# A change to a kernel

A Trainium2 kernel in raw Bass. Each change is traced through the code before it is run; then its result is given, and at the end why.

## The inputs

From the reference program:

~~~python
kernel_name = 'mk_pixart_resid_d4_seqx_r8_c10e00'
~~~

The reference program's inputs, by name, type and shape:

~~~text
x: float32 [64, 64, 128]
ctx_1024: float32 [64, 64, 128]
condB_tau: float32 [64]
fside_BxS2_0: float32 [64, 64]
condB_pt: float32 [64]
_lenS2: int32 [64]
L0_xcond_Wq: float32 [128, 128]
L0_xcond_bq: float32 [128]
L0_xcond_Wk: float32 [128, 128]
L0_xcond_bk: float32 [128]
L0_xcond_Wv: float32 [128, 128]
L0_xcond_bv: float32 [128]
L0_xcond_Wo: float32 [128, 128]
L0_xcond_bo: float32 [128]
L0_ffn_g_info: float32 [12, 2, 128]
L0_ffn_W_qkv: float32 [128, 384]
L0_ffn_W_proj: float32 [128, 128]
L0_ffn_b_proj: float32 [128]
L1_xcond_Wq: float32 [128, 128]
L1_xcond_bq: float32 [128]
L1_xcond_Wk: float32 [128, 128]
L1_xcond_bk: float32 [128]
L1_xcond_Wv: float32 [128, 128]
L1_xcond_bv: float32 [128]
L1_xcond_Wo: float32 [128, 128]
L1_xcond_bo: float32 [128]
L1_ffn_Wg: float32 [128, 8]
L1_ffn_We: float32 [128, 128]
L1_ffn_be: float32 [128]
L2_xcond_W_a: float32 [128, 128]
L2_xcond_W_c: float32 [128, 256]
L2_ffn_gate_w: float32 [128, 8]
L2_ffn_sh_gate: float32 [128, 256]
L2_ffn_sh_up: float32 [128, 256]
L2_ffn_sh_down: float32 [256, 128]
L2_ffn_rt_gate: float32 [8, 128, 256]
L2_ffn_rt_up: float32 [8, 128, 256]
L2_ffn_rt_down: float32 [8, 256, 128]
L3_xcond_Wq: float32 [128, 128]
L3_xcond_bq: float32 [128]
L3_xcond_Wk: float32 [128, 128]
L3_xcond_bk: float32 [128]
L3_xcond_Wv: float32 [128, 128]
L3_xcond_bv: float32 [128]
L3_xcond_Wo: float32 [128, 128]
L3_xcond_bo: float32 [128]
L3_ffn_Wr: float32 [8, 128]
L3_ffn_br: float32 [8]
L3_ffn_W1: float32 [8, 512, 128]
L3_ffn_b1: float32 [8, 512]
L3_ffn_W2: float32 [8, 128, 512]
L3_ffn_b2: float32 [8, 128]
~~~

## The kernel

This version passes the check below. Parts that the changes do not touch are left out, as marked.

~~~python
from contextlib import ExitStack
import numpy as np
import concourse.bass as bass
from concourse import mybir
from concourse.alu_op_type import AluOpType as ALU
ACT = mybir.ActivationFunctionType
AX = mybir.AxisListType
F32 = mybir.dt.float32
BF16 = mybir.dt.bfloat16
I32 = mybir.dt.int32
U32 = mybir.dt.uint32
B, S, D = 64, 64, 128
H, E = 16, 8
G = H // 2
TOK = B * S
TILES = TOK // 128
CHUNK = 512
CHUNKS = TOK // CHUNK
# ... lines 19 to 28 left out
UNIT = 4
UNITS = B // UNIT
RG = 4
HPR = H // RG
CST = [("ident", 128), ("v_mask", 16), ("add_left", 128), ("head4", HPR), ("heads_pad", 48),
       ("heads_rep", 128), ("mean_h", 8), ("first_w", NE), ("not_first", 256), ("upto", 128), ("below", 128),
       ("not_first8", 64), ("region", 64), ("idx_row", 64),
       ("idx_col", 1), ("half_f", 128), ("slot_no", SLOTS), ("row_no", TILES), ("spare_row", SLOTS)]
CST_AT = {}
CST_COLS = 0
# ... lines 39 to 41 left out
def constants():
# ... lines 43 to 46 left out
    parts = {
# ... lines 48 to 55 left out
        "not_first": np.tile(np.arange(TILES) > 0, NE)[None, :] + 0 * p[:, None],
# ... lines 57 to 64 left out
        "row_no": 128 * (SLOTS + np.arange(TILES))[None, :] + p[:, None],
        "spare_row": 128 * np.arange(SLOTS)[None, :] + p[:, None],
    }
    return np.concatenate([parts[n] for n, _ in CST], axis=1).astype(np.float32)
# ... lines 69 to 83 left out
def build(nc, a, out):
    ctx = ExitStack()
    with ctx:
# ... lines 87 to 90 left out
        def sem(name):
            return ctx.enter_context(nc.semaphore(name))
        X = sb("X", [128, TILES, D])
        ctxT = sb("ctxT", [128, TOK])
        QT = sb("QT", [128, TILES * (D + 2)])
        ROW = [D + 2, D + 1]
        rows_of_x = [QT[:, 0:TILES * w].rearrange("p (t d) -> p t d", d=w) for w in ROW]
# ... lines 98 to 101 left out
        cst = sb("cst", [128, CST_COLS])
        def const(name, rows=128):
            return cst[0:rows, CST_AT[name]:CST_AT[name] + dict(CST)[name]]
# ... lines 105 to 133 left out
        stats = sb("stats", [128, TILES, 6])
        lnw = sb("lnw", [128, 6, TILES])
        rstd = sb("rstd", [128, TILES])
        nmr = sb("nmr", [128, TILES])
# ... lines 138 to 151 left out
        rt = sb("rt", [128, 4, NE, TILES])
# ... lines 153 to 158 left out
        logit = sb("logit", [128, NE, TILES])
        oh = sb("oh", [128, NE, TILES])
# ... lines 161 to 173 left out
        gate = sb("gate", [128, 4, TILES])
# ... lines 175 to 177 left out
        be = sb("be", [128, D])
# ... lines 179 to 185 left out
        gcols = sb("gcols", [128, 2, TILES])
# ... lines 187 to 194 left out
        dest = sb("dest", [128, TILES], U32)
# ... lines 196 to 214 left out
        XS_ROWS = NE * TOK + (SLOTS - TILES) * 128
# ... lines 216 to 221 left out
        psS = [ps_sc[:, 512 * i:512 * i + 512] for i in range(2)]
        psP = [ps_sc[:, 1024 + 512 * i:1536 + 512 * i] for i in range(2)]
        psO = [ps_pt[:, 512 * i:512 * i + 512] for i in range(2)]
# ... lines 225 to 248 left out
        q_ready = sem("q_ready")
        k_ready = sem("k_ready")
# ... lines 251 to 255 left out
        bo_ready = sem("bo_ready")
        scores_ready = sem("scores_ready")
        max_ready = sem("max_ready")
        shifted = sem("shifted")
# ... lines 260 to 291 left out
        a_ready = sem("a_ready")
# ... lines 293 to 309 left out
        group_scan = sem("group_scan")
        group_rank = sem("group_rank")
        placed = sem("placed")
        counted = sem("counted")
        score_act = sem("score_act")
        scattered = sem("scattered")
        experts_loaded = sem("experts_loaded")
        tiles_loaded = [sem(f"tiles_loaded{i}") for i in range(2)]
        rows_out = [sem(f"rows_out{i}") for i in range(2)]
        rows_back = [sem(f"rows_back{i}") for i in range(4)]
        numbered = sem("numbered")
        row_nos = sem("row_nos")
# ... lines 322 to 342 left out
        GROUPS = CHUNKS // 2
        GROUP_STEPS = 7
        by_group = lambda x: x[:, :, :].rearrange("p e t -> p (e t)").rearrange("p (q e t) -> p q e t", q=GROUPS, e=NE)
# ... lines 346 to 367 left out
        reg_masked = sem("reg_masked")
        reg_kept = sem("reg_kept")
        REG_STEPS = B // 4
        UPD_OF = [0, 1, 2, 6]
        units_before = [UNITS * l for l in range(5)]
# ... lines 373 to 381 left out
        def _(sp):
            sp.dma_start(ctxT[:, 0:1024], a["ctxT"][:, 0:1024]).then_inc(ctx_first, 16)
            sp.dma_start(cst[:, :], a["cst"]).then_inc(cst_loaded, 16)
# ... lines 385 to 404 left out
            for h in range(2):
                sp.dma_start(gcols[64 * h:64 * h + 64, 0, :], a["pt2"][h:h + 1, :].broadcast_to([64, TILES])).then_inc(l2_loaded, 16)
# ... lines 407 to 409 left out
            def zero_rows(m):
                sp.wait_ge(zero_ready, 1)
                zeros = slots[:, :, :].rearrange("p s e -> p (s e)")[:, 0:2 * ROW[m]]
                n = XS_ROWS // 256
                sp.dma_start(xs_dram[m].rearrange("(t p r) d -> p t (r d)", p=128, r=2),
                             zeros.unsqueeze(1).broadcast_to([128, n, 2 * ROW[m]])).then_inc(zeroed, 16)
# ... lines 416 to 420 left out
                        at = 32 * r + 3 * h + j
                        sp.dma_start(delta_r[at:at + 1, :].rearrange("o (p k) -> o p k", k=S),
                                     dlb[32 * h:32 * h + 32, j, :]).then_inc(rows_moved, 16)
# ... lines 424 to 430 stand in the diff
                for h in range(3):
                    src = clsb[:, h // 2, :].rearrange("c (p h k) -> c p h k", h=2, k=S)[:, :, h % 2, :]
                    sp.dma_start(class_r[32 * r + h:32 * r + h + 1, :].rearrange("o (c p k) -> o c p k", c=CHUNKS, k=S),
                                 src).then_inc(class_moved, 16)
# ... lines 435 to 441 stand in the diff
                sp.dma_start(maskR[j:j + 1, :].rearrange("o (t j k) -> o t j k", j=2, k=S)[:, :, j, :],
                             wmaskb_by_tile[j]).then_inc(win_rows, 16)
            sp.wait_ge(scores_ready, units_before[3])
            sp.dma_start(QT[:, 0:TOK].rearrange("p (t d) -> p t d", d=D),
                         a["ctx_1024"].rearrange("b s d -> (b s) d").rearrange("(t p) d -> p t d", p=128)).then_inc(ctx2_loaded, 16)
            def mixture(m):
# ... lines 448 to 474 left out
                sp.wait_ge(scattered, 16 * TILES * (m + 1))
# ... lines 476 to 493 left out
            for q in range(4):
                sp.wait_ge(x_updated, TILES * 7 + 8 * q + 8)
# ... lines 496 to 498 left out
        def _(pool):
# ... lines 500 to 508 left out
                pool.wait_ge(consts_ready, 3 + 2 * i)
                pool.memset(v_groups[rows, :, 1 - i, :], 0.0).then_inc(consts_ready, 1)
                pool.memset(v_groups[rows, :, i, E], 1.0).then_inc(consts_ready, 1)
            pool.wait_ge(consts_ready, 7)
# ... lines 513 to 523 stand in the diff
                        pool.tensor_tensor(
# ... lines 525 to 533 stand in the diff
                    pool.wait_ge(q_ready, CHUNKS + c + 1)
                    q = QT[:, CHUNK * c:CHUNK * c + CHUNK]
                    pool.tensor_tensor(sq[c], q, q, ALU.mult).then_inc(squared, 1)
# ... lines 537 to 544 left out
            def registers():
# ... lines 546 to 562 left out
                unrolled(REG_STEPS, 1, step)
            attention(0)
            classes()
            registers()
            attention(1)
            attention(2)
# ... lines 569 to 573 left out
            pool.tensor_tensor(rows, rows, gcols[:, 1, :].unsqueeze(2).broadcast_to([128, TILES, D]), ALU.mult).then_inc(gauss_ready, 1)
            def keep_xt(k, turn, u, live):
                wait_reuse(pool, c_in_psum, k - 1)
                pool.wait_ge(xt_ready, CHUNKS * 4 + k + 1)
                pool.sem_inc(slot_free, 1)
                pool.tensor_copy(xt2[u], xts[u][:, :]).then_inc(x2_copied, 1)
            pipeline(pool, CHUNKS, 2, 0, keep_xt)
            def mixture(m):
# ... lines 582 to 589 left out
                for q in range(GROUPS):
                    pool.wait_ge(placed, GROUPS * m + q + 1)
                    if m == 0:
                        pool.wait_ge(scored, 2 * q + 2)
                    for t in range(8 * q, 8 * q + 8):
                        pool.indirect_dma_start(xs_dram[m][:, :], bass.IndirectOffsetOnAxis(dest[:, t:t + 1], 0),
                                                rows_of_x[m][:, t, :], None).then_inc(scattered, 16)
                def put_back(k, turn, u, live):
                    if u % 4 == 0:
                        pool.wait_ge(row_nos, before // 4 + 2 * turn + u // 4 + 1)
                    pool.wait_ge(e_y, before + k + 1)
                    pool.sem_inc(slot_free, 1)
                    pool.indirect_dma_start(ys_dram[:, :], bass.IndirectOffsetOnAxis(to_row[u // 4][:, u % 4:u % 4 + 1], 0),
# ... lines 603 to 614 left out
            attention(3)
            mixture(1)
        @block.vector
        def _(v):
# ... lines 619 to 634 left out
            def windows():
                v.wait_ge(cst_loaded, CST_DMAS * 16)
                v.wait_ge(l2_loaded, 80)
                v.tensor_scalar(winb[:, 2:3], winb[:, 0:1], -WINDOW, 0.0, ALU.add, ALU.max).then_inc(win_step, 1)
                v.tensor_scalar(winb[:, 3:4], winb[:, 0:1], WINDOW, None, ALU.add).then_inc(win_step, 1)
                v.tensor_copy(winb[:, 1:2], leni[:, :]).then_inc(win_step, 1)
                v.wait_ge(win_step, 3)
                v.tensor_tensor(winb[:, 3:4], winb[:, 3:4], winb[:, 1:2], ALU.min).then_inc(win_step, 1)
                v.tensor_scalar(wmask[:, 0, :], idx_row[0:64, :], winb[:, 2:3], -BIG, ALU.is_lt, ALU.mult).then_inc(win_step, 1)
                v.wait_ge(win_step, 5)
                v.tensor_scalar(wmask[:, 1, :], idx_row[0:64, :], winb[:, 3:4], -BIG, ALU.is_gt, ALU.mult).then_inc(win_step, 1)
                v.wait_ge(win_step, 6)
                v.tensor_tensor(wmaskb[:, :], wmask[:, 0, :], wmask[:, 1, :], ALU.min).then_inc(win_step, 1)
                v.tensor_scalar(gcols[:, 1, :], gcols[:, 0, :], idx_col, None, ALU.subtract).then_inc(gcol_step, 1)
                v.wait_ge(gcol_step, 1)
                v.tensor_tensor(gcols[:, 1, :], gcols[:, 1, :], gcols[:, 1, :], ALU.mult).then_inc(gcol_step, 1)
            def guides():
                v.wait_ge(g_loaded, 16)
                v.tensor_scalar(guide_pad, heads_pad, gcol[:, 0:1], None, ALU.mult).then_inc(sim_step, 1)
                v.tensor_tensor(gcol[:, 1:2], gcol[:, 0:1], gcol[:, 0:1], ALU.mult).then_inc(sim_step, 1)
            def tile_stats(ln, t):
                if ln == 0:
                    v.wait_ge(x_loaded, 64)
                else:
                    v.wait_ge(x_updated, TILES * (ln - 1) + t + 1)
                v.bn_stats(stats[:, bass.ds(t, 1), :].rearrange("p o c -> p (o c)"),
                           X[:, bass.ds(t, 1), :].rearrange("p o d -> p (o d)")).then_inc(stats_ready, 1)
            def norms(l):
                nonlocal n_ln
                v.wait_ge(stats_ready, TILES * (l + 1))
# ... lines 665 to 697 left out
            def take_values(l, c, slot):
                v.wait_ge(v_proj, CHUNKS * l + c + 1)
                v.tensor_copy(v_groups[0:64, bass.ds(c * CHUNKS * G, CHUNKS * G), 0, 0:E],
                              psO[slot][0:64, :].rearrange("p (g d) -> p g d", d=E)).then_inc(v_ready, 1)
# ... lines 702 to 710 left out
            def prepare(l, ln, tau):
                def step(k, turn, u, live):
# ... lines 713 to 718 left out
                    if live(2):
# ... lines 720 to 722 left out
                        v.scalar_tensor_tensor(
                            QT[:, bass.ds(c * CHUNK, CHUNK)].rearrange("p (b s) -> p b s", b=BPC),
                            psS[r][:, :].rearrange("p (b s) -> p b s", b=BPC), bqkv[:, l, 0:1],
                            tau[:, bass.ds(c * BPC, BPC)].unsqueeze(2).broadcast_to([128, BPC, S]),
                            ALU.add, ALU.mult).then_inc(q_ready, 1)
# ... lines 728 to 730 left out
            def attention(l):
                wb = units_before[l]
                masked = l == 1
                def scores(u):
                    n = wb + u
# ... lines 736 to 741 left out
                    if masked and u >= 2:
                        mix_registers(u - 2)
                    wait_reuse(v, p_turned, 4 * (n - 1))
                    for t in range(2):
                        g = slice(HPR * t, HPR * t + HPR)
                        v.wait_ge(max_ready, 2 * n + t + 1)
                        v.tensor_tensor(pr[:, t], sc[:, :, g], mx4[:, :, g].unsqueeze(3).broadcast_to([128, RG, HPR, S]),
                                        ALU.subtract).then_inc(shifted, 1)
                def values(u):
                    n = wb + u
# ... lines 752 to 758 left out
                def mix_registers(u):
                    of_reg = ots[:, :].rearrange("p (b s) -> p b s", s=S)[:, :, 0:REG]
                    v.wait_ge(o_evac, wb + u + 1)
                    v.scalar_tensor_tensor(of_reg, of_reg, 0.5, reg_out[:, UNIT * u:UNIT * u + UNIT, :],
                                           ALU.mult, ALU.add).then_inc(ots_mixed, 1)
                def update(u):
                    n = wb + u
                    t = 2 * u
                    v.wait_ge(y_ready, n + 1)
                    v.wait_ge(bo_added, TILES * l + t + 2)
                    xt = X[:, t:t + 2, :]
                    v.tensor_tensor(xt, psY[:, 0:256].rearrange("p (t d) -> p t d", d=D), xt, ALU.add).then_inc(x_updated, 2)
                def finish_registers():
                    v.wait_ge(reg_kept, REG_STEPS)
# ... lines 773 to 775 left out
                                    reg_all[:, :, 1, :], ALU.mult).then_inc(reg_ready, 1)
                    v.wait_ge(reg_ready, 1)
                for u in range(UNITS + 3):
                    if u < UNITS:
# ... lines 780 to 785 stand in the diff
                        values(u - 1)
                    if 2 <= u <= UNITS + 1:
                        update(u - 2)
# ... lines 789 to 791 left out
            def classes():
# ... lines 793 to 796 left out
                v.tensor_scalar(n2[0][:, :], psS[0][:, :], n2g[:, 0:1], None, ALU.mult).then_inc(sim_act, 1)
# ... lines 798 to 805 left out
                v.tensor_tensor(y, psS[1][:, :], y, ALU.mult).then_inc(sim_newton, 1)
# ... lines 807 to 827 left out
            def registers():
                kept = [xts[i][:, 0:8 * REG_ROWS] for i in range(2)]
                def step(k, turn, u, live):
                    s = u
                    if live(0):
                        sc = psS[s][:, 0:4 * S].rearrange("p (b s) -> p b s", b=4)
# ... lines 834 to 841 left out
                    if live(2):
# ... lines 843 to 845 left out
                        v.tensor_tensor(kept[s].rearrange(by_head, i=HPR, q=REG), psO[s][:, 0:8 * REG_ROWS].rearrange(by_head, i=HPR, q=REG),
                                        head4.unsqueeze(1).unsqueeze(3).broadcast_to([128, 8, HPR, REG]),
                                        ALU.mult).then_inc(reg_masked, 1)
                        v.wait_ge(reg_masked, k - 1)
                        v.tensor_reduce(reg_all[:, k - 2].rearrange("p j (b q) -> p (j b) q", q=REG),
                                        kept[s].rearrange("p (x i q) -> p x q i", i=HPR, q=REG), AX.X, ALU.add).then_inc(reg_kept, 1)
                unrolled(REG_STEPS, 2, step)
            def prepare_own():
                def step(k, turn, u, live):
# ... lines 855 to 857 left out
                    if live(1):
                        r = (u + 1) % 2
                        v.wait_ge(q_proj, CHUNKS + k)
                        v.tensor_scalar(QT[:, bass.ds((k - 1) * CHUNK, CHUNK)], psS[r][:, :], bqkv[:, 1, 0:1],
                                        float(E) ** -0.5, ALU.add, ALU.mult).then_inc(q_ready, 1)
                pipeline(v, CHUNKS, 2, 1, step)
            keys(0)
            v.wait_ge(w_loaded, W_DMAS * 16)
            v.wait_ge(bias_through, 1)
            v.tensor_tensor(bo[:, :, :].rearrange("p l d -> p (l d)"), psY[:, :],
# ... lines 868 to 875 stand in the diff
            classes()
            registers()
            attention(1)
# ... lines 879 to 881 left out
            attention(2)
# ... lines 883 to 885 left out
            def routing():
                n = 0
                by_tile = lambda x: x.rearrange("p e t -> p t e")
                best = lambda j: gate[:, j, :].unsqueeze(1).broadcast_to([128, NE, TILES])
# ... lines 890 to 894 left out
                v.scalar_tensor_tensor(rt[:, 1, :, :], rt[:, 0, :, :], 0.0, first_w.unsqueeze(2).broadcast_to([128, NE, TILES]),
# ... lines 896 to 901 left out
                v.tensor_copy(rt[:, 2, :, :], psO[0][:, 0:256].rearrange("p (e t) -> p e t", e=NE)).then_inc(route_step, 1)
# ... lines 903 to 908 left out
                v.tensor_tensor(flat(3), flat(3), psO[1][:, 0:256], ALU.add).then_inc(route_step, 1)
                v.wait_ge(route_step, n + 9)
            def mixture1():
                norms(3)
                def step(k, turn, u, live):
# ... lines 914 to 917 left out
                    if live(2):
                        r = u
                        v.wait_ge(route_pe, k - 1)
                        for h, ps in enumerate((psS[r], psO[r])):
# ... lines 922 to 950 left out
            def attention2():
                norms(4)
                def step(k, turn, u, live):
                    s, r = u, (u + 1) % 2
                    if live(1):
                        v.wait_ge(s2_ready, k)
                        wait_reuse(v, e2_ready, TPC * (k - 2))
                        v.tensor_reduce(nmx[r][:, :], psS[0][:, :].rearrange("p (t l) -> p t l", l=128), AX.X, ALU.max,
                                        negate=True).then_inc(nmx_ready, 1)
                    if live(0):
# ... lines 961 to 964 left out
                        v.tensor_copy(KT[:, bass.ds(k * CHUNK, CHUNK)], psP[0][:, :]).then_inc(a_ready, 1)
# ... lines 966 to 972 left out
                    if live(2):
# ... lines 974 to 978 left out
                        v.tensor_tensor(cx[s][:, :].rearrange("p (t d) -> p t d", d=D),
                                        psO[0][:, :].rearrange("p (t d) -> p t d", d=D),
# ... lines 981 to 983 left out
            def mixture(m):
# ... lines 985 to 990 left out
                def best_of(q):
                    n = GROUP_STEPS * (GROUPS * m + q)
# ... lines 993 to 1009 left out
                def place(q):
                    n = GROUP_STEPS * (GROUPS * m + q)
# ... lines 1012 to 1015 left out
                    v.wait_ge(group_rank, GROUPS * m + q + 1)
                    v.tensor_tensor(at[:, q], psP[q % 2][:, 0:64].rearrange("p (e t) -> p e t", e=NE), one[:, q],
# ... lines 1018 to 1024 left out
                    v.tensor_copy(dest[:, ts], gate[:, 1, ts]).then_inc(placed, 1)
                def step(k, turn, u, live):
# ... lines 1027 to 1031 left out
                    if live(2):
                        c = k - 2
                        v.wait_ge(route_pe, CHUNKS * (m + 1) + c + 1)
                        src = psO[c % 2][:, 0:NE * TPC].rearrange("p (t e) -> p e t", e=NE)
# ... lines 1036 to 1052 left out
                done(v.tensor_scalar(ei[:, 0, :], psO[0][:, 0:NE], 127.0, None, ALU.add))
# ... lines 1054 to 1075 left out
                def shared_step(k, turn, u, live):
                    if live(0):
                        for j in range(2):
# ... lines 1079 to 1081 left out
                            v.tensor_tensor(sh_h[u][j][:, :], sc2[j][:, :], psP[j][:, :], ALU.mult).then_inc(sh_hid, 1)
                    if live(1):
                        v.wait_ge(sh_out, k)
                        xc = X[:, bass.ds((k - 1) * TPC, TPC), :].rearrange("p t d -> p (t d)")
                        v.tensor_tensor(xc, psO[(u + 1) % 2][:, :], xc, ALU.add).then_inc(sh_added, 1)
                if m == 0:
                    pipeline(v, CHUNKS, 2, 1, shared_step)
                def expert_step(k, turn, u, live):
# ... lines 1090 to 1099 left out
                    if live(1):
                        r = (s + 1) % 2
                        if m == 0:
# ... lines 1103 to 1105 left out
                            v.scalar_tensor_tensor(hb[r][:, 0:F], psS[r][:, F:2 * F], score, act2[r][:, 0:F],
                                                   ALU.mult, ALU.mult).then_inc(e_h, 1)
                    if live(2):
                        v.wait_ge(e_hturned, before + k - 1)
                        wait_reuse(v, e_out, before + k - 3)
                        v.tensor_copy(hT[s][:, 0:F], psP[s][:, 0:F]).then_inc(e_hT, 1)
# ... lines 1112 to 1130 left out
            attention(3)
            mixture(1)
        @block.scalar
        def _(act):
# ... lines 1135 to 1148 left out
            def take_keys(l, c, slot):
                act.wait_ge(k_proj, CHUNKS * l + c + 1)
                act.activation(KT[:, bass.ds(c * CHUNK, CHUNK)], psP[slot][:, :], ACT.Identity,
                               bias=bqkv[:, l, 1:2]).then_inc(k_ready, 1)
            def take_upper_values(l, c, slot):
                act.wait_ge(v_proj, CHUNKS * l + c + 1)
                act.activation(v_groups[64:128, bass.ds(c * CHUNKS * G, CHUNKS * G), 1, 0:E],
                               psO[slot][64:128, :].rearrange("p (g d) -> p g d", d=E), ACT.Copy).then_inc(v_upper, 1)
# ... lines 1157 to 1163 left out
            def take_own(c):
# ... lines 1165 to 1168 left out
                act.activation(v_groups[0:64, c * CHUNKS * G:c * CHUNKS * G + CHUNKS * G, 0, 0:E],
                               psO[slot][0:64, :].rearrange("p (g d) -> p g d", d=E), ACT.Copy).then_inc(v_ready, 1)
            def attention(l):
                wb = units_before[l]
                def exponentials(u):
                    for t in range(2):
                        half_p = P_s[u % 2][:, 1024 * t:1024 * t + 1024]
                        act.wait_ge(shifted, 2 * (wb + u) + t + 1)
                        act.activation(half_p, half_p, ACT.Exp).then_inc(exp_ready, 1)
                def take_outputs(u):
                    n = wb + u
                    act.wait_ge(o_turned, n + 1)
                    wait_reuse(act, y_ready, n)
                    act.activation(ots[:, :], psY[:, 256:512], ACT.Copy).then_inc(o_evac, 1)
                def turned(u):
                    n = wb + u
                    wait_reuse(act, pv_ready, n)
                    for c in range(4):
                        act.wait_ge(p_turned, 4 * n + c + 1)
                        act.activation(P_t[:, 512 * c:512 * c + 512], ps_pt[:, 512 * (c % 2):512 * (c % 2) + 512],
                                       ACT.Copy).then_inc(p_evac, 1)
                for u in range(UNITS + 2):
                    if u >= 2:
                        take_outputs(u - 2)
                    if 1 <= u <= UNITS:
                        turned(u - 1)
                    if u < UNITS:
                        exponentials(u)
# ... lines 1197 to 1202 left out
            def registers():
                def step(k, turn, u, live):
                    s, r = u, (u + 1) % 2
                    if live(1):
                        act.wait_ge(reg_turned, k)
                        wait_reuse(act, reg_pv, k - 2)
                        act.activation(Pt[r][:, 0:4 * RG * REG_ROWS].rearrange("p (g q) -> p g q", q=REG_ROWS),
                                       psP[r].rearrange("p (g q) -> p g q", q=32)[:, :, 0:REG_ROWS], ACT.Copy).then_inc(reg_evac, 1)
# ... lines 1211 to 1216 left out
                unrolled(REG_STEPS, 1, step)
                act.wait_ge(reg_pv, REG_STEPS)
            act.wait_ge(w0_loaded, 32)
# ... lines 1220 to 1228 stand in the diff
            registers()
            attention(1)
            rstds(2)
            keys(2)
            prepare(2)
            attention(2)
# ... lines 1235 to 1248 left out
            def attention2():
                rstds(4)
                def step(k, turn, u, live):
                    s, r = u, (u + 1) % 2
                    if live(4):
                        act.wait_ge(cx_turned, k - 3)
                        wait_reuse(act, c_in_psum, k - 5)
                        act.activation(cxT[s][:, :], psP[1][:, :], ACT.Copy).then_inc(cxT_ready, 1)
                    if live(3):
                        act.wait_ge(at_turned, k - 2)
                        wait_reuse(act, cx_in_psum, k - 4)
                        act.activation(at2[r][:, :], psO[1][:, :], ACT.Copy).then_inc(at_ready, 1)
                    if live(2):
# ... lines 1262 to 1264 left out
                        for t in range(TPC):
                            act.activation(sc2[s][:, 128 * t:128 * t + 128], psS[0][:, 128 * t:128 * t + 128], ACT.Exp,
# ... lines 1267 to 1269 left out
                    if live(4):
                        act.wait_ge(c_in_psum, k - 3)
                        wait_reuse(act, x_updated, TILES * 4 + TPC * (k - 5))
                        act.activation(th[s][:, :], psS[1][:, :], ACT.Tanh).then_inc(th_ready, 1)
                pipeline(act, CHUNKS, 2, 4, step)
            mixture1()
            def mixture(m):
# ... lines 1277 to 1292 left out
                if m == 0:
                    def shared_step(k, turn, u, live):
                        for j in range(2):
                            act.wait_ge(sh_gate, 2 * k + j + 1)
                            wait_reuse(act, sh_hid, 2 * k + j - 1)
                            act.activation(sc2[j][:, :], psS[j][:, :], ACT.Silu).then_inc(sh_act, 1)
                    pipeline(act, CHUNKS, 2, 0, shared_step)
                def expert_step(k, turn, u, live):
                    s = u % 2
                    if live(1):
                        r = (s + 1) % 2
                        act.wait_ge(e_hidden, before + k)
                        if m == 0:
                            wait_reuse(act, e_h, before + k - 2)
                            score = by_row(xl[(u + 7) % 8 // 4], m)[:, (u + 3) % 4, D + 1:D + 2]
                            act.activation(act2[r][:, 0:F], psS[r][:, 0:F], ACT.Silu, scale=score).then_inc(e_act, 1)
                        else:
                            wait_reuse(act, e_hturned, before + k - 2)
                            act.activation(hb[r][:, 0:F], psS[r][:, 0:F], ACT.Relu).then_inc(e_h, 1)
                    if live(3):
# ... lines 1313 to 1316 left out
                        act.activation(ys[us // 4][:, 128 * (us % 4):128 * (us % 4) + 128], psO[(s + 1) % 2][:, 0:128],
# ... lines 1318 to 1325 left out
            prepare(6)
            attention(3)
            mixture(1)
# ... lines 1329 to 1334 stand in the diff
                    pe.wait_ge(xn_half, TPC // 2 * (CHUNKS * SHARED_LN.index(ln) + k + 1))
            def project_kv(l, c, src, slot):
                w = W[l]
                wait_reuse(pe, k_ready, CHUNKS * l + c - 1)
                pe.matmul(psP[slot][:, :], w[:, 1, :], src, start=True, stop=True).then_inc(k_proj, 1)
                wait_reuse(pe, v_ready, CHUNKS * l + c - 1)
                wait_reuse(pe, v_upper, CHUNKS * l + c - 1)
                for b in range(BPC):
                    for i in range(2):
                        mm = pe.matmul(psO[slot][64 * i:64 * i + 64, 64 * b:64 * b + 64], src[:, S * b:S * b + S],
# ... lines 1345 to 1352 left out
            def prepare(l, ln, kept=None):
                w = W[l]
                def step(k, turn, u, live):
# ... lines 1356 to 1362 left out
                    if live(1):
# ... lines 1364 to 1366 left out
                        wait_reuse(pe, q_ready, CHUNKS * l + k - 2)
                        x_t = xts[r][:, :] if kept is None else kept[:, bass.ds(c * CHUNK, CHUNK)]
                        pe.matmul(psS[r][:, :], w[:, 0, :], x_t, start=True, stop=True).then_inc(q_proj, 1)
                pipeline(pe, CHUNKS, 2, 1, step)
            def attention(l):
                wb = units_before[l]
                masked = l == 1
# ... lines 1374 to 1376 left out
                pe.wait_ge(q_ready, CHUNKS * (l + 1))
                if masked:
                    pe.wait_ge(class_moved, 16 * CLASS_ROWS)
                    pe.wait_ge(reg_shifted, REG_STEPS)
                    pe.wait_ge(reg_evac, REG_STEPS)
                def scores(u):
                    n = wb + u
                    pe.wait_ge(staged, 2 * (n + 1))
                    wait_reuse(pe, shifted, 2 * n)
                    for r in range(RG):
                        rows = slice(32 * r, 32 * r + (3 if masked else 6))
                        row = (class_r if masked else delta_r)[rows, 2 * S * u:2 * S * u + 2 * S]
                        row = row.rearrange("o (p k) -> o p k", k=S).unsqueeze(2)
                        bank = ps_sc[:, 512 * r:512 * r + 512].rearrange("p (t i k) -> p t i k", t=2, i=HPR)
                        if masked:
                            for t in range(2):
                                pe.matmul(bank[:, t], class_l[rows, 128 * (2 * u + t):128 * (2 * u + t) + 128],
                                          row[:, t].broadcast_to([3, HPR, S]), start=(t == 0), stop=False, skip_group_check=True)
                        else:
                            pe.matmul(bank, add_l[rows, :], row.broadcast_to([6, 2, HPR, S]), start=True, stop=False,
# ... lines 1397 to 1403 left out
                                               QT[rows, at:at + S], keys_by_head[u % 2][rows, 2 * t + b, :, :],
                                               start=False, stop=(t == 1), skip_group_check=True)
                    mm.then_inc(scores_ready, 1)
# ... lines 1407 to 1414 stand in the diff
                        mm = pe.transpose(ps_pt[:, 512 * (c % 2) + 128 * r:512 * (c % 2) + 128 * r + 128],
                                          P_s[u % 2][:, at:at + 128], ident)
                    mm.then_inc(p_turned, 1)
                def values(u, c):
                    n = wb + u
# ... lines 1420 to 1432 left out
                def turn_outputs(u):
                    n = wb + u
                    pe.wait_ge(ots_ready, n + 1)
                    wait_reuse(pe, x_updated, TILES * UPD_OF[l] + 2 * u if u else 0)
# ... lines 1437 to 1439 left out
                def project(u):
                    n = wb + u
                    pe.wait_ge(o_evac, n + 1)
                    if masked:
                        pe.wait_ge(ots_mixed, u + 1)
                    for t in range(2):
                        mm = pe.matmul(psY[:, 128 * t:128 * t + 128], ots[:, 128 * t:128 * t + 128], w[:, 3, :],
                                       start=True, stop=True)
                    mm.then_inc(y_ready, 1)
# ... lines 1449 to 1454 stand in the diff
                        turn(u - 1, 0)
                        turn(u - 1, 1)
                        values(u - 1, 0)
                        turn(u - 1, 2)
                    if u >= 2:
                        project(u - 2)
                    if 1 <= u <= UNITS:
                        values(u - 1, 1)
# ... lines 1463 to 1468 stand in the diff
                for j in range(TPC):
                    mm = pe.transpose((psT, psY)[u][:, 128 * j:128 * j + 128], xn[u][:, j, :], ident)
                mm.then_inc(xt_in_psum, 1)
            def ranks():
                pe.wait_ge(route_step, 5)
                cols = oh[:, :, :].rearrange("p e t -> p (e t)")
                pe.matmul(psO[0][:, 0:256], ones128[:, :], cols, start=True, stop=True).then_inc(rank_ready, 1)
                pe.matmul(psO[1][:, 0:256], upto, cols, start=True, stop=True).then_inc(rank_ready, 1)
            def mixture1():
                pe.wait_ge(w1f_loaded, 48)
                def step(k, turn, u, live):
                    if live(0):
                        turn_x(3, k, u)
                    if live(1):
# ... lines 1483 to 1485 left out
                        for j in range(TPC):
                            mm = pe.matmul((psS[r], psO[r])[j // 2][:, (NE + D) * (j % 2):(NE + D) * (j % 2 + 1)],
# ... lines 1488 to 1491 left out
            def attention2():
# ... lines 1493 to 1496 left out
                def step(k, turn, u, live):
                    s, r = u, (u + 1) % 2
                    if live(3):
                        pe.wait_ge(cx_ready, k - 2)
                        wait_reuse(pe, cxT_ready, k - 3)
                        for j in range(TPC):
                            mm = pe.transpose(psP[1][:, 128 * j:128 * j + 128], cx[r][:, 128 * j:128 * j + 128], ident)
                        mm.then_inc(cx_turned, 1)
                    if live(2):
                        pe.wait_ge(e2_ready, TPC * (k - 1))
                        wait_reuse(pe, at_ready, k - 2)
                        for j in range(TPC):
                            mm = pe.transpose(psO[1][:, 128 * j:128 * j + 128], sc2[s][:, 128 * j:128 * j + 128], ident)
                        mm.then_inc(at_turned, 1)
                    if live(1):
                        pe.wait_ge(xt_ready, CHUNKS * 4 + k)
                        pe.wait_ge(a_ready, k)
                        wait_reuse(pe, e2_ready, TPC * (k - 1))
                        pe.matmul(psS[0][:, :], half[:, :], maskR[0:2, bass.ds((k - 1) * CHUNK, CHUNK)], start=True, stop=False)
                        for j in range(TPC):
                            mm = pe.matmul(psS[0][:, 128 * j:128 * j + 128], xts[r][:, 128 * j:128 * j + 128],
                                           KT[:, bass.ds((k - 1) * CHUNK + 128 * j, 128)], start=False, stop=(j == TPC - 1))
                        mm.then_inc(s2_ready, 1)
                    if live(0):
                        turn_x(4, k, u)
                        wait_reuse(pe, a_ready, k)
                        pe.matmul(psP[0][:, :], wa[:, 0, :], ctxT[:, bass.ds(k * CHUNK, CHUNK)], start=True, stop=True).then_inc(a_in_psum, 1)
                    if live(3):
# ... lines 1525 to 1527 left out
                        for j in range(TPC):
                            cols = slice(128 * j, 128 * j + 128)
                            pe.matmul(psS[1][:, cols], xt2[r][:, cols], wa[:, 2, :], start=True, stop=False)
                            mm = pe.matmul(psS[1][:, cols], cxT[r][:, cols], wa[:, 1, :], start=False, stop=True)
                        mm.then_inc(c_in_psum, 1)
                    if live(2):
                        pe.wait_ge(at_ready, k - 1)
                        wait_reuse(pe, cx_ready, k - 2)
                        for j in range(TPC):
                            mm = pe.matmul(psO[0][:, 128 * j:128 * j + 128], at2[s][:, 128 * j:128 * j + 128],
                                           QT[:, bass.ds((k - 2) * CHUNK + 128 * j, 128)], start=True, stop=True)
                        mm.then_inc(cx_in_psum, 1)
                pipeline(pe, CHUNKS, 2, 3, step)
# ... lines 1541 to 1546 stand in the diff
                def rank(q):
                    pe.wait_ge(group_scan, GROUPS * m + q + 1)
                    wait_reuse(pe, placed, GROUPS * m + q - 1)
                    at = psP[q % 2][:, 0:64]
# ... lines 1551 to 1556 left out
                def step(k, turn, u, live):
# ... lines 1558 to 1565 left out
                    if live(1):
# ... lines 1567 to 1569 left out
                        for j in range(TPC):
                            mm = pe.matmul(psO[c % 2][:, NE * j:NE * j + NE], KT[:, CHUNK * c + 128 * j:CHUNK * c + 128 * j + 128],
# ... lines 1572 to 1574 left out
                for q in range(GROUPS):
                    mm = pe.matmul(psO[0][:, 0:NE], ones128[:, :], so_far(q).rearrange("p e t -> p (e t)"),
                                   start=(q == 0), stop=(q == GROUPS - 1))
                mm.then_inc(counted, 1)
                pe.wait_ge(experts_loaded, 16 * (6 if m == 0 else 10))
                def shared_step(k, turn, u, live):
                    if live(0):
                        for j in range(2):
                            for half, ps, made, free, n in ((0, psS, sh_gate, sh_act, 2 * k + j - 1), (1, psP, sh_up, sh_hid, 2 * k + j - 1)):
# ... lines 1584 to 1587 left out
                    if live(1):
# ... lines 1589 to 1593 left out
                        for t in range(TPC):
                            for j in range(2):
                                at = (NE + 1) * 512 + NE * 256 + 128 * j
# ... lines 1597 to 1602 stand in the diff
                    pe.wait_ge(sh_added, CHUNKS)
                pe.wait_ge(place_step, PLACE_STEPS[m + 1])
                if m == 1:
# ... lines 1606 to 1609 left out
                def expert_step(k, turn, u, live):
# ... lines 1611 to 1616 left out
                    if live(1):
# ... lines 1618 to 1622 left out
                        mm = pe.matmul(psS[r][:, :], xT[r], wv[:, bass.ds(e_in * 512, 512)], start=True, stop=(m == 0))
                        if m == 1:
                            mm = pe.matmul(psS[r][:, :], onesr[:, :], b1r[:, bass.ds(e_in * 512, 512)], start=False, stop=True)
# ... lines 1626 to 1628 left out
                    if live(2):
                        pe.wait_ge(e_h, before + k - 1)
                        wait_reuse(pe, e_hT, before + k - 3)
                        for j in range(F // 128):
                            mm = pe.transpose(psP[s][:, 128 * j:128 * j + 128], hb[s][:, 128 * j:128 * j + 128], ident)
                        mm.then_inc(e_hturned, 1)
                    if live(3):
# ... lines 1636 to 1638 left out
                        for j in range(F // 128):
                            mm = pe.matmul(psO[r][:, 0:128], hT[r][:, 128 * j:128 * j + 128],
                                           wv[:, bass.ds(e_back * F + (w_out_at + 128 * j), 128)], start=(j == 0),
                                           stop=(m == 0 and j == F // 128 - 1))
                        if m == 1:
                            mm = pe.matmul(psO[r][:, 0:128], onesr[:, :], b2r[:, bass.ds(e_back * D, D)], start=False, stop=True)
                        mm.then_inc(e_out, 1)
                pipeline(pe, tiles, 8, 3, expert_step)
            def classes():
# ... lines 1648 to 1658 left out
                pe.wait_ge(q_ready, 2 * CHUNKS)
                by_chunk(psS[1], guide_pad, lambda c: QT[:, CHUNK * c:CHUNK * c + CHUNK])
                own(0)
                pe.wait_ge(squared, CHUNKS)
                by_chunk(psS[0], heads_pad, lambda c: sq[c])
# ... lines 1664 to 1669 left out
            def registers():
                def mask(k):
                    wait_reuse(pe, reg_shifted, k - 1)
                    pe.matmul(psS[k % 2][:, 0:4 * S], ident8[:, k // 2:k // 2 + 1].broadcast_to([CHUNKS, 128]),
                              clsb[:, 5, 256 * (k % 2):256 * (k % 2) + 256], start=True, stop=False,
                              skip_group_check=True).then_inc(reg_masks, 1)
                def step(k, turn, u, live):
                    s, r = u, (u + 1) % 2
                    if live(0):
                        pe.wait_ge(reg_staged, k + 1)
                        pe.wait_ge(k_ready, CHUNKS + k // 2 + 1)
                        pe.wait_ge(reg_masks, k + 1)
                        for b in range(4):
                            at = k * 4 * S + S * b
                            for g in range(RG):
                                rows = slice(32 * g, 32 * g + 32)
                                mm = pe.matmul(psS[s][32 * g:32 * g + REG_ROWS, S * b:S * b + S],
# ... lines 1687 to 1689 left out
                        if k + 1 < REG_STEPS:
                            mask(k + 1)
                    if live(1):
                        pe.wait_ge(reg_exp, k)
                        pe.wait_ge(k_ready, CHUNKS * 2)
                        wait_reuse(pe, reg_evac, k - 2)
                        for b in range(4):
                            mm = pe.transpose(psP[r][:, 128 * b:128 * b + 128],
                                              reg_p[r][:, 128 * b:128 * b + 128], ident)
                        mm.then_inc(reg_turned, 1)
                    if live(2):
                        pe.wait_ge(reg_evac, k - 1)
                        pe.wait_ge(reg_values, k - 1)
                        wait_reuse(pe, reg_masked, k - 3)
                        by_group = Pt[s][:, 0:4 * RG * REG_ROWS].rearrange("p (b g q) -> p g b q", b=4, g=RG)
                        for b in range(4):
                            for g in range(RG):
                                pe.matmul(psO[s][32 * g:32 * g + 32, REG_ROWS * b:REG_ROWS * b + REG_ROWS],
                                          sc2[s][:, 128 * b + 32 * g:128 * b + 32 * g + 32],
                                          by_group[:, g, b, :], start=True, stop=True)
                        for g in range(RG):
                            mm = pe.matmul(psO[s][32 * g:32 * g + 32, 4 * REG_ROWS:8 * REG_ROWS], ones128[:, 0:32],
# ... lines 1712 to 1715 left out
                unrolled(REG_STEPS, 2, step)
# ... lines 1717 to 1724 left out
            pe.wait_ge(bo_ready, 1)
            prepare(0, 0)
            pe.wait_ge(rows_moved, 16 * DELTA_ROWS)
            attention(0)
# ... lines 1729 to 1731 left out
            attention(1)
            keys(2)
            prepare(2, 2)
            attention(2)
# ... lines 1736 to 1743 left out
            attention(3)
            mixture(1)
LAYERS = ("L0_xcond", "L1_xcond", "L3_xcond")
def kernel(**inputs):
# ... lines 1748 to 1765 left out
    arrays["cst"] = constants()
# ... lines 1767 to 1770 left out
    arrays["pt2"] = np.ascontiguousarray(i["condB_pt"].reshape(TILES, 2).T)
    arrays["condB_pt"] = np.ascontiguousarray(i["condB_pt"].reshape(TILES, 2).T).reshape(B, 1)
    arrays["lenS2"] = np.ascontiguousarray(i["_lenS2"].reshape(TILES, 2).T).reshape(B, 1)
# ... lines 1774 to 1788 left out
~~~

## The check

Each version is built for the chip and then run in the instruction-level simulator with its race detector on. The run must end, and the outputs must be finite and agree with the reference within bounds. A version can fail by a data race, a semaphore race, a deadlock, NaN or inf, wrong values, a read of memory that it has not written, or a refusal by the build. The simulator fills memory that was never written with NaN and refuses most reads of bytes that still belong to an earlier tile.

## Change 1, to the kernel above

~~~diff
--- before.py
+++ after.py
@@ -424,7 +424,8 @@
             sp.wait_ge(rows_moved, 16 * DELTA_ROWS)
             sp.dma_start(dl[:, 1, :], a["L3_ffn_b1"]).then_inc(b_loaded, 16)
             sp.dma_start(b2l[:, 1, :], a["L3_ffn_b2"]).then_inc(b_loaded, 16)
-            zero_rows(0)
+            for m in range(2):
+                zero_rows(m)
             sp.wait_ge(sim_step, 12)
             sp.wait_ge(sim_pool, 6)
             for r in range(RG):
@@ -435,7 +436,6 @@
                 for h in range(2):
                     sp.dma_start(class_l[32 * r + h:32 * r + h + 1, :].rearrange("o (c k) -> o c k", c=CHUNKS),
                                  clsb[:, 3 + h, :]).then_inc(class_moved, 16)
-            zero_rows(1)
             sp.wait_ge(win_step, 7)
             sp.wait_ge(win_filled, 1)
             for j in range(2):
@@ -513,11 +513,9 @@
             def attention(l):
                 wb = units_before[l]
                 pool.wait_ge(w_loaded, W_DMAS * 16)
-                pool.wait_ge(q_ready, CHUNKS * (l + 1))
-                pool.wait_ge(bo_ready, 1)
-                pool.wait_ge(k_ready, CHUNKS * (l + 1))
-                for u in range(UNITS):
+                def stage(u):
                     by_head = keys_by_head[u % 2]
+                    pool.wait_ge(k_ready, CHUNKS * l + u // 2 + 1)
                     wait_reuse(pool, scores_ready, wb + u - 1)
                     for h in range(2):
                         at = (u * UNIT + 2 * h) * S
@@ -525,9 +523,19 @@
                             by_head[:, 2 * h:2 * h + 2, :, :],
                             KT[:, at:at + 2 * S].rearrange("p (b k) -> p b k", k=S).unsqueeze(2).broadcast_to([128, 2, HPR, S]),
                             head4.unsqueeze(1).unsqueeze(3).broadcast_to([128, 2, HPR, S]), ALU.mult).then_inc(staged, 1)
+                def add_bias(u):
                     t = 2 * u
                     pool.tensor_tensor(X[:, t:t + 2, :], X[:, t:t + 2, :], bo[:, l, :].unsqueeze(1).broadcast_to([128, 2, D]),
                                        ALU.add).then_inc(bo_added, 2)
+                stage(0)
+                stage(1)
+                pool.wait_ge(q_ready, CHUNKS * (l + 1))
+                pool.wait_ge(bo_ready, 1)
+                add_bias(0)
+                add_bias(1)
+                for u in range(2, UNITS):
+                    stage(u)
+                    add_bias(u)
             pool.tensor_copy(ident8[:, :], ident[0:CHUNKS, 0:CHUNKS]).then_inc(consts_ready, 1)
             def classes():
                 for c in range(CHUNKS):
@@ -780,6 +788,9 @@
                         scores(u)
                         if masked and u == 0:
                             finish_registers()
+                    elif l == 0 and u == UNITS:
+                        windows()
+                        guides()
                     elif masked and u < UNITS + 2:
                         mix_registers(u - 2)
                     if 1 <= u <= UNITS:
@@ -868,8 +879,6 @@
                             bo[:, :, :].rearrange("p l d -> p (l d)"), ALU.add).then_inc(bo_ready, 1)
             norms(0)
             prepare(0, 0, tau_s)
-            windows()
-            guides()
             attention(0)
             norms(1)
             prepare_own()
@@ -1220,9 +1229,9 @@
             keys(0)
             rstds(0)
             prepare(0)
+            attention(0)
             act.wait_ge(gcol_step, 2)
             act.activation(gcols[:, 1, :], gcols[:, 1, :], ACT.Exp, scale=-1.0 / DEV_POW).then_inc(gauss_ready, 1)
-            attention(0)
             rstds(1)
             prepare(1)
             classes()
@@ -1329,6 +1338,10 @@
         @block.tensor
         def _(pe):
             pe.wait_ge(w0_loaded, 32)
+            as_bf16 = cst[:, 0:256].bitcast(BF16)
+            def keep_clock(bank, n):
+                for _ in range(n):
+                    pe.matmul(bank, as_bf16[:, 0:128], as_bf16, start=True, stop=True)
             def normalised(ln, k):
                 pe.wait_ge(xn_ready, TPC * (CHUNKS * ln + k + 1))
                 if ln in SHARED_LN:
@@ -1407,8 +1420,6 @@
                 def turn(u, c):
                     n = wb + u
                     pe.wait_ge(exp_ready, 2 * n + c // 2 + 1)
-                    if masked and u == 0:
-                        pe.wait_ge(reg_masked, REG_STEPS)
                     wait_reuse(pe, p_evac, 4 * n + c - 1)
                     for r in range(RG):
                         at = 1024 * (c // 2) + 256 * r + 128 * (c % 2)
@@ -1449,6 +1460,14 @@
                 for u in range(UNITS + 2):
                     if u < UNITS:
                         scores(u)
+                    if u == 0:
+                        if masked:
+                            pe.wait_ge(reg_masked, REG_STEPS)
+                        keep_clock(psO[1], 18)
+                    if u == UNITS:
+                        pe.wait_ge(shifted, 2 * (wb + UNITS))
+                    if u >= UNITS:
+                        keep_clock(psS[0], 5)
                     if u >= 2:
                         turn_outputs(u - 2)
                     if 1 <= u <= UNITS:
@@ -1463,6 +1482,8 @@
                         turn(u - 1, 3)
                         values(u - 1, 2)
                         values(u - 1, 3)
+                if l != 1:
+                    keep_clock(psS[0], 18)
             def turn_x(ln, k, u):
                 normalised(ln, k)
                 wait_reuse(pe, xt_ready, CHUNKS * ln + k - 1)
@@ -1541,6 +1562,9 @@
             def mixture(m):
                 ln, F, tiles, before = MOE[m]
                 pe.wait_ge(mw_loaded, 48)
+                if m == 0:
+                    pe.wait_ge(a_ready, CHUNKS)
+                    keep_clock(psP[0], 28)
                 one, scan = by_group(oh), by_group(rt[:, 2])
                 flat = lambda x, q: x[:, q].rearrange("p e t -> p (e t)")
                 so_far = lambda q: scan[:, q, :, 7:8]
@@ -1597,6 +1621,10 @@
                                 mm = pe.matmul(psO[r][:, 128 * t:128 * t + 128], sh_h[r][j][:, 128 * t:128 * t + 128],
                                                wv[:, at:at + 128], start=(j == 0), stop=(j == 1))
                         mm.then_inc(sh_out, 1)
+                if m == 1:
+                    pe.wait_ge(placed, GROUPS * 2)
+                    pe.wait_ge(scattered, 16 * (TILES * 2 - 6))
+                    keep_clock(psP[1], 36)
                 if m == 0:
                     pe.wait_ge(placed, GROUPS)
                     pipeline(pe, CHUNKS, 2, 1, shared_step)
~~~

### Trace

1. The diff, in order.
   - SP: `zero_rows(1)` moves up beside `zero_rows(0)` (`xs_dram[1]`, `zeroed`).
   - Pool `attention`: `stage(0)` and `stage(1)` run before the `q_ready` and `bo_ready` waits, with a `k_ready` wait per unit (`keys_by_head`, `KT`, `X`).
   - Vector: `windows()` and `guides()` move into `attention(0)` at `u == UNITS`.
   - ScalarE: the Gaussian Exp on `gcols[:, 1, :]` moves behind `attention(0)`.
   - PE: `keep_clock` writes dummy bf16 products of `cst[:, 0:256]` into `psO[1]`, `psS[0]`, `psP[0]` and `psP[1]`. The `reg_masked` wait moves out of `turn`. New waits name `shifted`, `a_ready`, `placed` and `scattered`.

2. `zero_rows(1)`. It waits for `zero_ready` 1 and reads the same `slots` zeros as `zero_rows(0)`. No SP wait stood on `zeroed` between the two DMAs before, so both could already be in flight. They write different DRAM tensors, `xs_dram[0]` and `xs_dram[1]`. The consumer's `zeroed` wait is left out. The issue order and the total of 32 are unchanged.

3. Pool staging, values. Unit u reads KT columns 256u to 256u+255, so two units make a 512-column chunk. The waits for l = 0 are: u=0 and 1 need `k_ready` 1, u=8 needs 5, u=15 needs 8. `take_keys` increments after each chunk, in chunk order. For l = 1 the counts are 9 to 16. Each covers exactly the chunk read.

4. Pool staging, reuse and constants. Does the early `stage(1)` overwrite a live buffer or wait on its own layer? `wait_reuse(pool, scores_ready, wb + u - 1)` gives wb-1 for u=0 and wb for u=1, both previous-layer counts. For u=2 it is wb+1, the first reader of slot 0. `head4` lies in `cst`. Pool copies `ident`, also in `cst`, to `ident8` before `attention(0)`, so its access to constants does not depend on the removed early `q_ready` wait. `add_bias` changes X and still follows `q_ready` and `bo_ready`. All sixteen additions still raise `bo_added` by 2 in order. Any alias of `keys_by_head` is left out.

5. Windows. Could the branch drop `mix_registers` for the masked layer? It requires `l == 0`, so l = 1 at u=16 and 17 still takes the masked branch. `windows()` waits for `cst_loaded` and `l2_loaded` 80, fed by early SP DMAs. SP waits for `win_step` 7 only after `sim_step` 12, which later vector work in `classes()` produces. `guides()` still precedes that work. ScalarE waits for `gcol_step` 2 after its own `attention(0)`, and the vector reaches it without needing that Exp. Pool uses `gcols` only after `attention(2)`. No cycle.

6. Dummy operands. 256 fp32 columns bitcast to 512 bf16 columns. The stationary operand is [128,128], the moving operand [128,512], and the output is 512 fp32, one whole bank. The Trainium skill's PSUM page allows one matmul output of at most one bank. `start=True` begins a new accumulation, and the real matmuls and transposes that later use these banks overwrite the results. No printed line consumes a dummy result.

7. `psO[1]` at u=0. Previously the first transpose came behind `exp_ready`. Are the last value readers finished now? PE waits for all `q_ready`. In layer 0 the vector finishes `keys(0)` before its `prepare(0)` increments that semaphore. ScalarE finishes `keys(0)` before its `prepare(0)` makes the normalised X that PE transposes for `q_proj`. Layer 2 has the same order. In layer 1 the bank is read by `reg_masked` operations, and PE now waits for `reg_masked` 16 directly before the dummies. The wait removed from `turn(0, 0)` is thus earlier, not lost. Layer 3's preparation calls are left out in part.

8. `psS[0]`. Its attention readers are the vector's maximum and subtraction. At u=16 PE waits for `shifted` 2·(wb+16), covering units 0 to 15. Can that deadlock? Vector `scores(15)` precedes `values(14)`. Its reuse needs `p_turned` 4·(wb+14), reached by PE at u=14. In layer 1 it also needs `mix_registers(13)`, whose `o_evac` follows PE's `turn_outputs(13)` at u=15. None requires PE's u=16 work. The 18 dummies after the loop remain behind this wait, and later PE writes to the bank follow in PE order. The PSUM page says matmuls start and complete in program order.

9. `psP[0]` in `mixture(0)`. `attention2` writes `psP[0]` eight times, and each vector copy increments `a_ready`. The wait for 8 covers the final copy. `cx_turned` uses `psP[1]`, another bank. `rank(0)` later writes `psP[0]` on the same PE queue.

10. `psP[1]` in `mixture(1)`. With `GROUPS` 4, ranks 1 and 3 use this bank. `placed` 8 follows the read of `at[:, 3]`, so no rank reader survives. Pool scatters after `placed` and needs nothing PE produces after this point, so the `scattered` wait terminates.

11. The `scattered` threshold is 16·(64−6) = 928, while the total is 1024. Can different increments meet it? The Trainium skill's DMA page says completion is not FIFO per issuing engine, and that an intermediate count does not identify finished DMAs. The wait therefore does not prove that the first 58 scatters landed. PE uses no scattered row behind it: it only starts dummies, whose bank is protected by `placed`. SP still waits for all 1024 before reading back. The data outcome does not vary. Whether the detector objects to such a partial count is not settled by the printed lines.

12. No data race, cycle or altered value follows from the traced lines. The riskiest bank access is `keep_clock(psO[1], 18)`, closed by the `q_ready` chain in layer 0 and by `reg_masked` 16 in layer 1. The main residual risk is a semaphore-race report on the partial `scattered` count. The forecast is a pass, with that doubt.

Verdict before the run: it passes the check (chance of passing: 62 in 100).

### Result

The version failed with a semaphore race.

~~~text
SemaphoreRace: PE (I-17484) waits for semaphore $188 scattered >= 928, which can be met by Pool (I-1576) (incremented it to 528), Pool (I-1579) (incremented it to 544), Pool (I-1582) (incremented it to 560), Pool (I-1585) (incremented it to 576), Pool (I-1588) (incremented it to 592), Pool (I-1591) (incremented it to 608), Pool (I-1594) (incremented it to 624), Pool (I-1597) (incremented it to 640), Pool (I-1601) (incremented it to 656), Pool (I-1604) (incremented it to 672), Pool (I-1607) (incremented it to 688), Pool (I-1610) (incremented it to 704), Pool (I-1613) (incremented it to 720), Pool (I-1616) (incremented it to 736), Pool (I-1619) (incremented it to 752), Pool (I-1622) (incremented it to 768), Pool (I-1626) (incremented it to 784), Pool (I-1629) (incremented it to 800), Pool (I-1632) (incremented it to 816), Pool (I-1635) (incremented it to 832), Pool (I-1638) (incremented it
~~~

## Trying a fix

Step 11 isolates this fault: PE (I-17484) waits for `scattered` >= 928 out of 1024, and the Pool scatters listed from 528 upward, before the message is cut, can meet it in varying combinations. The wait must count all 64 scatters, keeping the dummies anchored to them.

~~~diff
--- before.py
+++ after.py
@@ -1624,5 +1624,5 @@
                 if m == 1:
                     pe.wait_ge(placed, GROUPS * 2)
-                    pe.wait_ge(scattered, 16 * (TILES * 2 - 6))
+                    pe.wait_ge(scattered, 16 * TILES * 2)
                     keep_clock(psP[1], 36)
                 if m == 0:
~~~

The count becomes 1024, which needs every increment of all 64 scatters, so no subset can meet the wait. SP waits for the same count in `mixture(1)`. Pool needs only `placed` from the printed lines to issue the scatters, so no cycle is expected. What remains is a second fault hidden by this report, such as a moved vector step or a dummy bank whose readers are partly left out. Chance of passing: 88 in 100.

The patched version passed the check.

The pass confirms that the count of 1024 removes the semaphore race and that no second fault showed; the patched version was not run on a chip. It adds more order than the dummies need, since they read no scattered row, and no longer lets them start while scatters are in flight. `placed` already protects `psP[1]`, so dropping the wait is another possible repair. No run tested any other hunk alone.

## Why change 1 failed

For a wait for at least a count, an increment it does not count but that could stand in for a counted one must be ordered after the wait or after the increments it counted. In `mixture(1)` only `placed` waits stand between groups of eight scatters, so neither holds for the last six. Before the change, SP's `sp.wait_ge(scattered, 16 * TILES * (m + 1))` left out none already issued.

On a chip (not run) the code shows only a variable start time for the dummies: checker only.

The trace in hindsight. Step 11 reached the place and then left it open. It computed 928 against 1024, asked "Can different increments meet it?", and stated that completion is not FIFO. That already answers yes. It then weighed whether data could be harmed and wrote that the detector's view "is not settled by the printed lines".

The check names a semaphore race separately from a data race, whatever is read behind the wait. The loop `for t in range(8 * q, 8 * q + 8)` has no completion wait between DMAs, and the threshold stands six increments below the total. Those lines showed before the run that different completions can meet the wait.

Step 12 carried the error on by ranking this finding as residual risk and forecasting a pass. Step 10 holds for termination and for the bank, but neither question concerns which increment meets the wait. The other hunks remain in the patched version, whose pass agrees with the closures of steps 2 to 9.

To carry over. When a wait on a semaphore counts less than the increments that can be in flight together, check that each increment it leaves out is ordered after the wait or after the increments it counts. If one that could stand in for a counted increment is ordered after neither, expect a semaphore race in this check even if nothing behind the wait uses the data.
